# A change to a kernel

A Trainium2 kernel in raw Bass. Each change is traced through the code before it is run; then its result is given, and at the end why.

## The inputs

From the reference program:

~~~python
kernel_name = 'mk_audio_tower_d2_tok_audfeat768_r4_9f91c8'
~~~

The reference program's inputs, by name, type and shape:

~~~text
x: float32 [32, 750, 192]
L0_attn_Wq: float32 [192, 64]
L0_attn_Wk: float32 [192, 64]
L0_attn_Wv: float32 [192, 192]
L0_attn_Wf: float32 [192, 64]
L0_attn_bf: float32 [64]
L0_attn_Wo: float32 [192, 192]
L0_attn_gamma: float32 [192]
L0_attn_beta: float32 [192]
L0_ffn_router_w: float32 [192, 8]
L0_ffn_w_gate: float32 [8, 192, 192]
L0_ffn_w_up: float32 [8, 192, 192]
L0_ffn_w_down: float32 [8, 192, 192]
L0_ffn_ws_gate: float32 [192, 768]
L0_ffn_ws_up: float32 [192, 768]
L0_ffn_ws_down: float32 [768, 192]
L0_ffn_sg_w: float32 [192, 1]
L0_ffn_sg_b: float32 [1]
L1_attn_Wq: float32 [192, 192]
L1_attn_bq: float32 [192]
L1_attn_Wk: float32 [192, 192]
L1_attn_bk: float32 [192]
L1_attn_Wv: float32 [192, 192]
L1_attn_bv: float32 [192]
L1_attn_Wo: float32 [192, 192]
L1_attn_bo: float32 [192]
L1_ffn_in_weight: float32 [768, 192]
L1_ffn_in_bias: float32 [768]
L1_ffn_out_weight: float32 [768, 192]
~~~

## The kernel

This version passes the check below. Parts that the changes do not touch are left out, as marked.

~~~python
from contextlib import ExitStack
import concourse.bass as bass
from concourse import mybir
ALU = mybir.AluOpType
ACT = mybir.ActivationFunctionType
AX = mybir.AxisListType
F32 = mybir.dt.float32
F16 = mybir.dt.float16
BF16 = mybir.dt.bfloat16
I32 = mybir.dt.int32
U32 = mybir.dt.uint32
EXP_LN = "natural_log_exp_and_others"
GELU = "gelu_and_others"
RMAX = bass.bass_isa.ReduceOp.max
P = 128
HALF = 64
NT = 3
N = NT * P
D = 192
M0 = 64
E0 = 8
HS0 = 768 // P
HT1 = 768 // P
NH = 12
DH = D // NH
NG = NH // 2
LOG2E = 1.4426950408889634
BITS = float(1 << 23)
ROUND = 1.5 * BITS
MAXSCALE = 64.0
# ... lines 31 to 36 stand in the diff
C_R = C_V + D
RW = 16
# ... lines 39 to 44 left out
NTAB = 64
# ... lines 46 to 68 left out
    def __init__(self, sem, per_batch, base=0):
        self.sem, self.per_batch, self.base = sem, per_batch, base
    def nth(self, b, k=None):
        return b * self.per_batch + (self.base + self.per_batch if k is None else self.base + k)
# ... lines 73 to 75 left out
def room(batches):
    return batches * N + TILE
def tower(nc, x, w_a, w_b, we_a, we_b, w_down_e, wq_a, wq_b, w_down0, w_out1, w_o, consts, params, out):
    B, S, _ = x.shape
    LAST = (S - 4 * P + 1) // 2
    CAPR = room(B)
    NTILE = 2 * B * N // TILE + E0
    base_dram = nc.dram_tensor("base_scratch", (B, P, NT, D), F32).ap()
# ... lines 84 to 92 stand in the diff
    with ctx:
        def sb(name, shape, dt=F32):
            return ctx.enter_context(nc.sbuf_tensor(name, shape, dt))
        based = []
        def sig(name, per_batch=1, base=0):
            made = Signal(ctx.enter_context(nc.semaphore(name)), per_batch, base)
            if base:
                based.append(made)
            return made
        passed = ctx.enter_context(nc.semaphore("passed"))
        def stand(eng):
            eng.sem_inc(passed, 1)
        def live(b):
            return not isinstance(b, int) or 0 <= b < B
# ... lines 107 to 110 left out
        wo = sb("wo", [P, 5, D])
# ... lines 112 to 123 left out
        xsT_a = sb("xsT_a", [P, N])
        xsT_b = sb("xsT_b", [P, N])
        prob = sb("prob", [P, NT, P])
        probT = sb("probT", [P, NT, P])
# ... lines 128 to 138 left out
        rstds = [sb(n, [P, NT]) for n in ("rstd_0", "rstd_1", "rstd_2")]
        st, mv, var_eps, rstd = sts[0], mvs[0], vars_[0], rstds[0]
# ... lines 141 to 147 stand in the diff
        forget = sb("forget", [P, N])
        decay = sb("decay", [P, N])
# ... lines 150 to 169 left out
        place = sb("place", [P, NT, E0])
        placed = sb("placed", [P, NT, 2, E0])
# ... lines 172 to 180 stand in the diff
        absmax = sb("absmax", [P, 2])
        stat3 = sb("stat3", [P, B * NT, 2])
# ... lines 183 to 186 left out
        qnat = sb("qnat", [P, NT, 2 * P], F16)
        qT = [sb(n, [P, 2, N], F16)[:] for n in ("qT_0", "qT_1")]
# ... lines 189 to 204 left out
        nm = [sb("nm_a", [P, NT, 2, 3, GA], F16), sb("nm_b", [P, NT, 2, 3, NG - GA], F16)]
        rows = [hnT_a[:].bitcast(F16)[0:6 * GA, 0:N], hnT_a[:].bitcast(F16)[0:6 * (NG - GA), N:2 * N]]
        mvq = sb("mvq", [P, NT, 2])
        rstdq = sb("rstdq", [P, NT])
        qx = xn3
# ... lines 210 to 219 stand in the diff
        x_tile = [silu[:].rearrange("p a n -> p (a n)").bitcast(F16).rearrange("p (a n) -> p a n", n=TILE),
                  ffx[:].rearrange("p b a n -> p (b a n)")[:, 0:3 * TILE].rearrange("p (a n) -> p a n", n=TILE)]
# ... lines 222 to 224 left out
        s_tile = [[flat_stack[:, (2 * p + c) * TILE:(2 * p + c + 1) * TILE] for c in range(2)] for p in range(2)]
        h_tile = [[flat_gu[:, (2 * p + c) * TILE:(2 * p + c + 1) * TILE] for c in range(2)] for p in range(2)]
        tile_i = sb("tile_i", [P, NTAB], I32)
        weight_i = sb("weight_i", [P, NTAB], I32)
        down_i = sb("down_i", [P, NTAB], I32)
        tail_i = sb("tail_i", [P, E0], I32)
        count = sb("count", [P, E0])
        ntile = sb("ntile", [P, E0])
# ... lines 233 to 238 stand in the diff
        first = sb("first", [P, NTAB])
        passed_by = sb("passed_by", [P, NTAB])
# ... lines 241 to 251 left out
        ps = ctx.enter_context(nc.psum_tensor("ps", [P, 8, 512], F32))
# ... lines 253 to 263 left out
        def cols(t, k=1):
            return slice(t * P, (t + k) * P)
# ... lines 266 to 274 left out
        def tokens_stationary(out_, act, c, m, t, first=True):
# ... lines 276 to 279 left out
        CH = 1152
# ... lines 281 to 293 left out
        def staged(n, k):
            at, wide = (flat_stack, CH) if n % 2 == 0 else (flat_gu, CH) if n < EX0 else (flat_hid, XW)
# ... lines 296 to 301 left out
        with nc.Block() as block:
            @block.sync
            def _(sp):
                sp.dma_start(cst[:], consts).then_inc(s_const.sem, 16)
                sp.dma_start(par[:], params).then_inc(s_const.sem, 16)
                sp.dma_start(wo[:], w_o).then_inc(s_const.sem, 16)
                sp.wait_ge(s_const.sem, s_const.nth(0))
            @block.vector
            def _(dve):
                dve.wait_ge(s_const.sem, s_const.nth(0))
                nc.vector.tensor_copy(id16[:], ident).then_inc(passed, 1)
                nc.vector.tensor_tensor(ahead[:], mask, ident, ALU.subtract).then_inc(passed, 1)
                nc.vector.tensor_scalar(neg_bf[:], par[:, V_BF:V_BF + 1], -1.0, None, ALU.mult).then_inc(passed, 1)
                nc.vector.tensor_scalar(neg_sg[:], par[:, V_SG:V_SG + 1], -1.0, None, ALU.mult).then_inc(passed, 1)
                nc.vector.tensor_copy(filled[:], cst[:, K_CAP:K_CAP + E0]).then_inc(passed, 1)
                nc.vector.memset(absmax[:], 0.0).then_inc(passed, 1)
                nc.vector.memset(everyone[:], 1.0).then_inc(passed, 1)
                nc.vector.memset(largest[:], 0.0).then_inc(passed, 1)
                for p in range(2):
                    nc.vector.tensor_scalar(mark[p][:, :, :, 0], cst[:, K_OWN:K_OWN + 2 * NT].rearrange("p (t i) -> p t i", i=2),
                                            float(2 * N * (p - 2)), None, ALU.add).then_inc(passed, 1)
                for e in range(2 * E0):
                    last = nc.vector.tensor_scalar(nobody[:, e, :, 0], cst[:, K_NONE:K_NONE + 4], float(2 * B * N + e * TILE),
                                                   None, ALU.add)
                last.then_inc(passed, 1)
# ... lines 327 to 332 stand in the diff
                nc.gpsimd.memset(nothing[:], 0.0).then_inc(passed, 1)
                nc.gpsimd.memset(neghalf[:], -0.5).then_inc(passed, 1)
                nc.gpsimd.memset(prob[:], 0.0).then_inc(passed, 1)
                nc.gpsimd.memset(vals[:, :, D:D + 1], 1.0).then_inc(passed, 1)
# ... lines 337 to 375 left out
        xh_ready = sig("xh_ready", 4)
        xh_stored = sig("xh_stored", 16)
# ... lines 378 to 383 left out
        pos_step = sig("pos_step", 5)
        scattered = sig("scattered", 2 * NT * 16)
# ... lines 386 to 392 stand in the diff
        silu_ready = sig("silu_ready", HS0)
# ... lines 394 to 406 left out
        with nc.Block() as block:
            @block.sync
            def _(sp):
# ... lines 410 to 425 left out
                def transpose_rows(r, p):
# ... lines 427 to 433 stand in the diff
                    stand(sp)
                    sp.dma_start_transpose(ffx[:, p], x16_dram[p]).then_inc(fx_landed.sem, 16)
# ... lines 436 to 471 left out
                load_chunk(11)
# ... lines 473 to 480 stand in the diff
                for b in range(TAIL, B + 1):
                    step(b, b % 2)
                sp.wait_ge(base_stored.sem, base_stored.nth(B - 1))
                sp.wait_ge(blanked.sem, blanked.nth(0, 2 * E0 * 16))
            @block.gpsimd
            def _(pool):
                def split_rows(r, p):
                    pool.wait_ge(xn_ready[2].sem, xn_ready[2].nth(r))
                    if live(r - 2):
                        pool.wait_ge(scattered.sem, scattered.nth(r - 2))
                        pool.wait_ge(xh_stored.sem, xh_stored.nth(r - 2))
                    stand(pool)
                    nc.gpsimd.tensor_copy(xh[p][:, :, 0:P], xn3[:, :, 0:P]).then_inc(xh_ready.sem, 1)
                    nc.gpsimd.tensor_copy(xh[p][:, :, 2 * P:2 * P + HALF], xn3[:, :, P:D]).then_inc(xh_ready.sem, 1)
                    pool.wait_ge(xh_ready.sem, xh_ready.nth(r, 2))
                    nc.gpsimd.tensor_tensor(xh[p][:, :, P:2 * P], xn3[:, :, 0:P], xh[p][:, :, 0:P],
                                            ALU.subtract).then_inc(xh_ready.sem, 1)
                    nc.gpsimd.tensor_tensor(xh[p][:, :, 2 * P + HALF:XW], xn3[:, :, P:D], xh[p][:, :, 2 * P:2 * P + HALF],
                                            ALU.subtract).then_inc(xh_ready.sem, 1)
                def front_rstd(b, n):
                    pool.wait_ge(ln_step[n].sem, ln_step[n].nth(b, 2))
                    stand(pool)
                    nc.gpsimd.tensor_scalar(vars_[n][:], mvs[n][:, :, 1], 1e-5, None, ALU.add).then_inc(ln_step[n].sem, 1)
# ... lines 504 to 544 stand in the diff
                    step(b, b % 2)
                with pool.Fori(1, TAIL, 2) as b:
                    step(b, 1)
                    step(b + 1, 0)
# ... lines 549 to 555 stand in the diff
                    for t in range(NT):
                        last = nc.tensor.transpose(bank[0][:, cols(t)], src[:, t, 0:P], ident)
                    last.then_inc(done.sem, 1)
                    for t in range(NT):
                        last = nc.tensor.transpose(bank[1][0:HALF, cols(t)], src[:, t, P:D], ident)
# ... lines 561 to 657 left out
                def shared_out(o, t):
                    pe.wait_ge(hid_ready.sem, hid_ready.nth(o))
                    if live(o + 1):
                        pe.wait_ge(pos_step.sem, pos_step.nth(o + 1))
# ... lines 662 to 724 left out
            def _(act):
                def weights_high(n):
                    act.wait_ge(s_stage[n % 2].sem, s_stage[n % 2].nth(n // 2))
                    for k, (_, hi, _, _) in enumerate(chunks[n]):
                        nc.scalar.activation(hi, staged(n, k), ACT.Copy).then_inc(s_hi.sem, 1)
                def copy_segments(q):
                    act.wait_ge(xsT_psum.sem, xsT_psum.nth(q, 1))
                    nc.scalar.activation(xsT_a[:], F[0][:, 0:N], ACT.Copy).then_inc(xsT_ready.sem, 1)
# ... lines 733 to 738 left out
                def copy_segment_weights(s):
                    act.wait_ge(probT_psum.sem, probT_psum.nth(s))
                    nc.scalar.activation(probT[:], F[1][:, 0:N].rearrange("p (t n) -> p t n", t=NT),
                                         ACT.Copy).then_inc(probT_ready.sem, 1)
# ... lines 743 to 763 left out
                def copy_linear_scores(l):
# ... lines 765 to 767 left out
                    nc.scalar.activation(att[:, 1, cols(2)], L[1][:, cols(1)], ACT.Copy).then_inc(att_off.sem, 1)
# ... lines 769 to 826 left out
            def _(dve):
# ... lines 828 to 830 left out
                def weights_low(n):
                    for k, (_, hi, lo, rows_) in enumerate(chunks[n]):
                        dve.wait_ge(s_hi.sem, s_hi.nth(n, k + 1))
                        nc.vector.tensor_tensor(lo, staged(n, k)[rows_], hi[rows_], ALU.subtract).then_inc(s_lo.sem, 1)
# ... lines 835 to 850 left out
                def split_low(s):
                    dve.wait_ge(x_hi.sem, x_hi.nth(s, 1))
                    nc.vector.tensor_tensor(attn_x[1][:], F[0][:, 0:N], attn_x[0][:], ALU.subtract).then_inc(x_lo.sem, 1)
                    dve.wait_ge(x_hi.sem, x_hi.nth(s, 2))
                    nc.vector.tensor_tensor(attn_x[2][HALF:P], F[1][0:HALF, 0:N], attn_x[2][0:HALF],
                                            ALU.subtract).then_inc(x_lo.sem, 1)
                def copy_segments(q):
                    dve.wait_ge(xsT_psum.sem, xsT_psum.nth(q, 2))
                    nc.vector.tensor_copy(xsT_b[0:HALF], F[1][0:HALF, 0:N]).then_inc(xsT_ready.sem, 1)
                def segment_shift(s):
# ... lines 861 to 863 left out
                    for c, r in enumerate(halves):
                        dve.wait_ge(seg_step.sem, seg_step.nth(s, c + 1))
                        nc.vector.tensor_tensor(prob[r, :, r], S0[r, :, r],
                                                rowmax[r].unsqueeze(2).broadcast_to([HALF, NT, HALF]),
                                                ALU.subtract).then_inc(shifted0.sem, 1)
# ... lines 869 to 901 left out
                def mask_linear_scores(l):
                    dve.wait_ge(att_psum.sem, att_psum.nth(l))
                    for j in range(NT):
                        src = L[0][:, cols(0)] if j == 0 else L[1][:, cols(2 * (j - 1))]
                        nc.vector.tensor_tensor(att[:, j, cols(j)], src, mask, ALU.mult).then_inc(att_diag.sem, 1)
# ... lines 907 to 916 left out
                def scale_and_shift(l):
                    dve.wait_ge(xnT_psum[1].sem, xnT_psum[1].nth(l, 2))
                    nc.vector.tensor_scalar(hnT_b[0:HALF], L[1][0:HALF, 0:N], par[0:HALF, V_GB:V_GB + 1],
                                            par[0:HALF, V_BB:V_BB + 1], ALU.mult, ALU.add).then_inc(hnT_ready.sem, 1)
# ... lines 921 to 927 left out
                def top_two(r):
# ... lines 929 to 943 left out
                    nc.vector.tensor_tensor(gexp[:, :, 0], top[:, :, 1], top[:, :, 0], ALU.subtract).then_inc(topf_ready.sem, 1)
# ... lines 945 to 951 left out
                def positions(r, p):
# ... lines 953 to 959 stand in the diff
                    nc.vector.tensor_tensor(filled[:], filled[:], TOTAL, ALU.add).then_inc(pos_step.sem, 1)
                    nc.vector.tensor_tensor(placed[:], hot[:], place[:].unsqueeze(2).broadcast_to([P, NT, 2, E0]),
                                            ALU.mult).then_inc(pos_step.sem, 1)
                    dve.wait_ge(pos_step.sem, pos_step.nth(r, 3))
                    nc.vector.tensor_reduce(pos_f[:], placed[:], AX.X, ALU.add).then_inc(pos_step.sem, 1)
                    dve.wait_ge(pos_step.sem, pos_step.nth(r, 4))
                    nc.vector.tensor_copy(pos_i[p][:], pos_f[:]).then_inc(pos_step.sem, 1)
                def gate_weights(b, p):
                    dve.wait_ge(gexp_ready.sem, gexp_ready.nth(b))
# ... lines 969 to 975 stand in the diff
                    dve.wait_ge(gate_step.sem, gate_step.nth(b, 2))
                    nc.vector.tensor_scalar(gden[:, :, 1], grec[p][:, :, 1], -1.0, 1.0, ALU.mult, ALU.add).then_inc(gate_step.sem, 1)
                    dve.wait_ge(gate_step.sem, gate_step.nth(b, 3))
                    nc.vector.tensor_tensor(mark[p][:, :, 0, 1], grec[p][:, :, 0], gden[:, :, 1], ALU.mult).then_inc(gate_step.sem, 1)
                    dve.wait_ge(gate_step.sem, gate_step.nth(b, 4))
                    nc.vector.tensor_tensor(mark[p][:, :, 1, 1], mark[p][:, :, 0, 1], gexp[:, :, 0], ALU.mult).then_inc(gate_step.sem, 1)
# ... lines 982 to 1068 left out
        mark_landed = [sig("mark_even_landed", 16), sig("mark_odd_landed", 16)]
        owner_ready = sig("owner_ready", 2)
        xr_landed = [sig("x_even_landed", 16), sig("x_odd_landed", 16)]
# ... lines 1072 to 1075 left out
        silu1_ready = sig("silu1_ready", 4)
        hid1_ready = sig("hid1_ready", 4)
# ... lines 1078 to 1084 stand in the diff
            def _(sp):
                def load_rows(k, p):
                    if not isinstance(k, int) or k >= 1:
# ... lines 1088 to 1106 stand in the diff
                load_marks(0, 0)
                load_marks(0, 1)
# ... lines 1109 to 1118 left out
            def _(pool):
                def send_rows(k, p):
                    pool.wait_ge(mark_landed[p].sem, mark_landed[p].nth(k))
# ... lines 1122 to 1124 left out
                    nc.gpsimd.tensor_copy(owner[p][:], mark_tile[p][:, :, 0]).then_inc(owner_ready.sem, 1)
# ... lines 1126 to 1128 left out
                    for c in range(4):
                        to = bass.IndirectOffsetOnAxis(ap=owner[p][:, c:c + 1], axis=0)
                        nc.gpsimd.indirect_dma_start(yt_dram[:, :], to, y_tile[p][:, c, :], None).then_inc(y_sent[p].sem, 16)
                for p in range(2):
                    nc.gpsimd.memset(h_tile[p][1][0:HALF], 0.0).then_inc(half_clear.sem, 1)
# ... lines 1134 to 1141 left out
            def _(pe):
                def gates(k, p):
                    pe.wait_ge(xr_landed[p].sem, xr_landed[p].nth(k))
# ... lines 1145 to 1175 left out
            def _(act):
                def silus(k, p):
# ... lines 1178 to 1182 left out
                    nc.scalar.activation(s_tile[p][1][lower], MT[p][0:HALF], ACT.Silu).then_inc(silu1_ready.sem, 1)
                def copy_rows(k, p):
                    act.wait_ge(y_psum.sem, y_psum.nth(k, p + 1))
                    act.wait_ge(mark_landed[p].sem, mark_landed[p].nth(k))
                    if not isinstance(k, int) or k >= 1:
                        act.wait_ge(y_sent[p].sem, y_sent[p].nth(k - 1))
# ... lines 1189 to 1195 stand in the diff
                silus(1, 0)
                copy_rows(0, 1)
# ... lines 1198 to 1207 left out
            def _(dve):
# ... lines 1209 to 1262 left out
                with dve.Fori(1, NPAIR) as k:
# ... lines 1264 to 1271 stand in the diff
        h3_ready = sig("h3_ready")
# ... lines 1273 to 1280 left out
        with nc.Block() as block:
# ... lines 1282 to 1304 left out
            def _(pool):
# ... lines 1306 to 1309 left out
                def last_norm(c, p):
# ... lines 1311 to 1317 left out
                    nc.gpsimd.tensor_copy(stat3[:, bass.ds(c * NT, NT), :], mv3[p][:]).then_inc(stat_kept.sem, 1)
                    nc.gpsimd.tensor_copy(rstd3[:, bass.ds(c * NT, NT)], inv3[p][:]).then_inc(stat_kept.sem, 1)
# ... lines 1320 to 1329 left out
            def _(act):
                def centre(c, k, p):
                    act.wait_ge(ln3_stat.sem, ln3_stat.nth(c))
                    nc.scalar.activation(minus[p][:], mv3[p][:, :, 0], ACT.Copy, scale=-1.0).then_inc(centred_ready.sem, 1)
# ... lines 1334 to 1390 left out
        Q = [ps[:, 4, 0:N], ps[:, 5, 0:N]]
# ... lines 1392 to 1415 left out
        max_ready = sig("max_ready", NH * NT)
# ... lines 1417 to 1422 left out
        sT_psum = sig("sT_psum", NH * NT)
        p_ready = sig("p_ready", NH * NT)
# ... lines 1425 to 1431 stand in the diff
        hbo_ready = sig("hbo_ready", base=1)
# ... lines 1433 to 1449 left out
        with nc.Block() as block:
# ... lines 1451 to 1539 left out
            def _(pool):
                def statistics(b):
                    pool.wait_ge(xq_ready.sem, xq_ready.before(b))
                    stand(pool)
                    nc.gpsimd.tensor_copy(mvq[:], stat3[:, bass.ds(b * NT, NT), :]).then_inc(stat_ready.sem, 1)
                    nc.gpsimd.tensor_copy(rstdq[:], rstd3[:, bass.ds(b * NT, NT)]).then_inc(stat_ready.sem, 1)
# ... lines 1546 to 1550 left out
                def split(b, i):
                    pool.wait_ge(full_ready.sem, full_ready.nth(b, i + 1))
                    pool.wait_ge(parts_stored.sem, parts_stored.before(b))
                    stand(pool)
                    nc.gpsimd.tensor_copy(hi16[i], full[i]).then_inc(hi_ready.sem, 1)
                    pool.wait_ge(hi_ready.sem, hi_ready.nth(b, i + 1))
                    nc.gpsimd.tensor_tensor(lo16[i], full[i], hi16[i], ALU.subtract).then_inc(lo_ready.sem, 1)
                def maxima_parts(b, c):
# ... lines 1559 to 1570 left out
                    nc.gpsimd.tensor_tensor(nmr[:, :, :, g], nmf[:, :, :, g], nm[c][:, :, :, 0, :],
                                            ALU.subtract).then_inc(nm_step.sem, 1)
                    pool.wait_ge(nm_step.sem, nm_step.nth(b, k + 3))
                    stand(pool)
                    nc.gpsimd.tensor_copy(nm[c][:, :, :, 1, :], nmr[:, :, :, g]).then_inc(nm_step.sem, 1)
                    pool.wait_ge(nm_step.sem, nm_step.nth(b, k + 4))
                    nc.gpsimd.tensor_tensor(nm[c][:, :, :, 2, :], nmr[:, :, :, g], nm[c][:, :, :, 1, :],
                                            ALU.subtract).then_inc(nm_step.sem, 1)
                def deviation(f):
                    pool.wait_ge(ln4_stat.sem, ln4_stat.nth(f))
                    stand(pool)
# ... lines 1582 to 1616 stand in the diff
                    nc.gpsimd.memset(stacks[par_], 0.0).then_inc(cleared2.sem, 1)
# ... lines 1618 to 1621 left out
                for i in range(3):
                    split(0, i)
# ... lines 1624 to 1633 left out
            def _(pe):
# ... lines 1635 to 1689 left out
                def weigh_values(b, par_, s, first):
# ... lines 1691 to 1694 left out
                    if m == 0 and (j >= 2 or not first):
                        pe.wait_ge(ct_free.sem, ct_free.nth(b, j - 1))
                    ct = CT[(par_ + j) % 2]
                    for k in range(4):
                        at = (4 * j + k) * 2 * DH
                        last = nc.tensor.matmul(ct[k * 32:k * 32 + 32], v1[par_][m][:, at:at + 2 * DH],
                                                pT[(4 * s + k) % 12].bitcast(F32), start=m == 0, stop=m == NT - 1)
                    last.then_inc(pv_done.sem, 1)
# ... lines 1703 to 1712 stand in the diff
                    for t in range(NT):
                        last = nc.tensor.transpose(Q[q][:, cols(t)], xn[:, t, 0:P], ident)
                    last.then_inc(xn4T_psum.sem, 1)
                    for t in range(NT):
                        last = nc.tensor.transpose(Q[1 - q][0:HALF, cols(t)], xn[:, t, P:D], ident)
                    last.then_inc(xn4T_psum.sem, 1)
                def ffn_in(f, i, q):
# ... lines 1720 to 1724 left out
                    weights_stationary(Q[q], ffn_x, C_IN + i * P, P).then_inc(in_psum.sem, 1)
# ... lines 1726 to 1847 left out
            def _(act):
                def copy_quant(b, par_, q):
                    act.wait_ge(qT_psum.sem, qT_psum.nth(b))
                    nc.scalar.activation(qT[par_].rearrange("p c n -> p (c n)"), Q16[q][:, 0:2 * N],
                                         ACT.Copy).then_inc(qT_ready.sem, 1)
# ... lines 1853 to 1865 left out
                def split_high(f, q):
                    act.wait_ge(xn4T_psum.sem, xn4T_psum.nth(f, 1))
                    nc.scalar.activation(ffn_x[0][:], Q[q], ACT.Copy).then_inc(x4_hi.sem, 1)
                    act.wait_ge(xn4T_psum.sem, xn4T_psum.nth(f, 2))
                    nc.scalar.activation(ffn_x[2][0:HALF], Q[1 - q][0:HALF], ACT.Copy).then_inc(x4_hi.sem, 1)
# ... lines 1871 to 1876 left out
                def copy_rows(b, c, q):
                    act.wait_ge(nmT_psum.sem, nmT_psum.nth(b, c + 1))
                    nc.scalar.activation(rows[c], Q16[q][0:rows[c].shape[0], 0:N], ACT.Copy).then_inc(rows_ready.sem, 1)
# ... lines 1880 to 1929 left out
            def _(dve):
                def quantise(b, k):
# ... lines 1932 to 1945 left out
                    if k == 3:
                        dve.wait_ge(xq_ready.sem, xq_ready.nth(b, 3))
                        nc.vector.tensor_scalar(qnat[:, :, 0:D], qx[:], ROUND, None, ALU.subtract).then_inc(qnat_ready.sem, 1)
                        nc.vector.tensor_scalar(qnat[:, :, D:2 * P], qx[:, :, P:D], ROUND, None,
                                                ALU.subtract).then_inc(qnat_ready.sem, 1)
# ... lines 1951 to 1964 left out
                C3 = ctt[:].rearrange("p (c i) -> p c i", i=32)
                def context_inverse(b, par_, j, first):
                    if j > 0 or not first:
                        dve.wait_ge(cx_ready.sem, cx_ready.nth(b, j))
                    dve.wait_ge(pv_done.sem, pv_done.nth(b, 3 * j + 3))
                    nc.vector.transpose(ctt[:], CT[(par_ + j) % 2]).then_inc(ct_free.sem, 1)
                    dve.wait_ge(ct_free.sem, ct_free.nth(b, j + 1))
                    nc.vector.reciprocal(sinv[:], C3[:, :, DH]).then_inc(cx_step.sem, 1)
                def context(b, j, first):
# ... lines 1974 to 1984 stand in the diff
                    if c == 0:
                        dve.wait_ge(hbo_ready.sem, hbo_ready.nth(f))
                    nc.vector.tensor_tensor(h4[par_][:, t0:t1, :], Q[q][:, 0:(t1 - t0) * D].rearrange("p (t d) -> p t d", d=D),
# ... lines 1988 to 2004 left out
                def split_low(f, q):
                    dve.wait_ge(x4_hi.sem, x4_hi.nth(f, 1))
                    nc.vector.tensor_tensor(ffn_x[1][:], Q[q], ffn_x[0][:], ALU.subtract).then_inc(x4_lo.sem, 1)
                    dve.wait_ge(x4_hi.sem, x4_hi.nth(f, 2))
                    nc.vector.tensor_tensor(ffn_x[2][HALF:P], Q[1 - q][0:HALF], ffn_x[2][0:HALF],
                                            ALU.subtract).then_inc(x4_lo.sem, 1)
                def add_ffn(e, par_, t, q):
# ... lines 2012 to 2014 left out
                    nc.vector.tensor_tensor(ho[:, t, :], Q[q][:, 0:D], h4[par_][:, t, :], ALU.add).then_inc(ho_ready.sem, 1)
                def step(b, par_, first, attn, nxt, n3, f, e):
                    q0, q1 = par_, 1 - par_
                    for s in range(NS):
                        for k in range(4):
# ... lines 2020 to 2023 left out
                            if k == 1 and s == 1 and f is not None:
# ... lines 2025 to 2032 stand in the diff
                                add_attention(f, 1 - par_, 1, q1)
                                norm_statistics(f, 1 - par_)
                            if k == 3 and s == 3:
                                if attn:
                                    context_inverse(b, par_, 0, first)
                                if e is not None:
                                    add_ffn(e, par_, 1, q0)
                            if k == 1 and s == 4:
                                if attn:
                                    context(b, 0, first)
# ... lines 2043 to 2050 stand in the diff
                                    add_ffn(e, par_, 2, q0)
                                if nxt:
# ... lines 2053 to 2059 left out
                                quantise(b + 3, 1)
                            if k == 3 and s == 6 and attn:
# ... lines 2062 to 2069 stand in the diff
                                quantise(b + 3, 3)
                dve.wait_ge(allmax_ready.sem, allmax_ready.nth(0))
# ... lines 2072 to 2104 left out
def kernel(x, L0_attn_Wq, L0_attn_Wk, L0_attn_Wv, L0_attn_Wf, L0_attn_bf, L0_attn_Wo, L0_attn_gamma, L0_attn_beta,
# ... lines 2106 to 2111 left out
    def f(a):
        return np.asarray(a)
# ... lines 2114 to 2116 left out
    cols = [f(L0_attn_Wq), f(L0_attn_Wk), f(L0_attn_Wf), f(L0_attn_Wf), f(L0_attn_Wv), f(L0_ffn_router_w),
# ... lines 2118 to 2129 left out
    def stack(w):
        w = f(w)
        return w.reshape(w.shape[0], NH, DH).transpose(0, 2, 1).reshape(w.shape[0], D)
    def three(q, k):
        return np.concatenate([q[:, 0:P], q[:, P:D], k[:, P:D], k[:, 0:P]], axis=1)
    wq_a, wq_b = rows(np.concatenate([three(stack(L1_attn_Wq), stack(L1_attn_Wk)), f(L1_attn_Wv)], axis=1))
    def tiles(w):
        return np.ascontiguousarray(f(w).reshape(-1, P, D).transpose(1, 0, 2))
    w_down0 = tiles(L0_ffn_ws_down)
    w_out1 = tiles(L1_ffn_out_weight)
# ... lines 2140 to 2146 stand in the diff
    consts[:, K_MASK:K_MASK + P] = r[None, :] >= r[:, None]
    consts[:, K_SGN] = np.where(r < M0, -1, 1)
    consts[:, K_MAXROW] = np.where((r % HALF >= 3 * DH) & (r % HALF < 3 * DH + 3), MAXSCALE, 0)
# ... lines 2150 to 2170 left out
        args.append(nc.dram_tensor(name, a.shape, mybir.dt.from_np(a.dtype), kind="ExternalInput").ap())
# ... lines 2172 to 2175 left out
~~~

## The check

Each version is built for the chip and then run in the instruction-level simulator with its race detector on. The run must end, and the outputs must be finite and agree with the reference within bounds. A version can fail by a data race, a semaphore race, a deadlock, NaN or inf, wrong values, a read of memory that it has not written, or a refusal by the build. The simulator fills memory that was never written with NaN and refuses most reads of bytes that still belong to an earlier tile.

## Change 1, to the kernel above

~~~diff
--- before.py
+++ after.py
@@ -31,6 +31,7 @@
 TILE = 4 * P
 XW = 3 * P
 EW = 4 * XW
+XP = XW + 32
 C_QK = 0
 C_F = C_QK + 2 * M0
 C_V = C_F + 2 * M0
@@ -84,9 +85,9 @@
     h2_dram = nc.dram_tensor("h2_scratch", (B, P, NT, D), F32).ap()
     h3_dram = nc.dram_tensor("h3_scratch", (B, P, NT, D), F32).ap()
     x16_dram = nc.dram_tensor("x16_scratch", (2, N, XW), F16).ap()
-    xg_dram = nc.dram_tensor("routed_x_scratch", (E0 * CAPR + E0 * TILE, XW), F16).ap()
+    xi_dram = nc.dram_tensor("routed_x_scratch", (E0 * CAPR + E0 * TILE, XP // 2), I32).ap()
+    xg_dram = xi_dram.bitcast(F16)
     yt_dram = nc.dram_tensor("routed_y_scratch", (2 * B * N + 2 * E0 * TILE, D), F32).ap()
-    mark_dram = nc.dram_tensor("routed_mark_scratch", (E0 * CAPR + E0 * TILE, 2), F32).ap()
     parts_dram = nc.dram_tensor("parts_scratch", (2, 2, 3, D, N), F16).ap()
     rows_dram = [nc.dram_tensor(name, (6 * g, N), F16).ap() for name, g in (("rows_a_scratch", GA), ("rows_b_scratch", NG - GA))]
     ctx = ExitStack()
@@ -141,7 +142,11 @@
         xn = sb("xn", [P, NT, D])
         xn3 = sb("xn3", [P, NT, D])
         attn_x = [sb(n, [P, N], F16)[:] for n in ("attn_xa_hi", "attn_xa_lo", "attn_xb")]
-        xh = [sb("xh_even", [P, NT, XW], F16), sb("xh_odd", [P, NT, XW], F16)]
+        rows_out = [sb("rows_even", [P, NT, 2, XP], F16), sb("rows_odd", [P, NT, 2, XP], F16)]
+        xh = [w[:, :, 0, 0:XW] for w in rows_out]
+        rows_int = [w[:].rearrange("p t i c -> p (t i c)").bitcast(I32).rearrange("p (t i c) -> p t i c", t=NT, i=2) for w in rows_out]
+        mark = [w[:].rearrange("p t i c -> p (t i c)").bitcast(F32).rearrange("p (t i c) -> p t i c", t=NT, i=2)[:, :, :, XW // 2:XW // 2 + 2]
+                for w in rows_out]
         ffx = sb("ffx", [P, 2, 3, N], F16)
         ffn_xs = [[ffx[:, p, j, :] for j in range(3)] for p in range(2)]
         ffn_x = ffn_xs[0]
@@ -172,9 +177,9 @@
         pos_f = sb("pos_f", [P, NT, 2])
         pos_i = [sb("pos_even", [P, NT, 2], U32), sb("pos_odd", [P, NT, 2], U32)]
         filled = sb("filled", [P, E0])
-        mark = [sb("mark_even", [P, NT, 2, 2]), sb("mark_odd", [P, NT, 2, 2])]
         nothing = sb("nothing", [P, 4, XW], F16)
         nobody = sb("nobody", [P, 2 * E0, 4, 2])
+        nobody16 = nobody[:].rearrange("p e k c -> p (e k c)").bitcast(F16).rearrange("p (e k c) -> p e k c", e=2 * E0, k=4)
         silu = sb("silu", [P, 2, N])
         gu = sb("gu", [P, HS0, N])
         hid = sb("hid", [P, 3, N])
@@ -210,10 +215,8 @@
         pT = [big[:, n * N:(n + 1) * N].bitcast(I32) for n in range(12)]
         ctt = qd
         sinv = sb("sinv", [P, NH])
-        cxT = [w.bitcast(F16)[:, 0:N] for w in (xsT_a[:], xsT_b[:], probT[:].rearrange("p t n -> p (t n)"))]
-        cx16 = sb("cx16", [P, NH, 2 * DH], F16)
+        cxT = [xsT_a[:], xsT_b[:], probT[:].rearrange("p t n -> p (t n)")]
         act6 = [hid[:, j, :] for j in range(3)] + [att[:, j, :] for j in range(3)]
-        wo_hi, wo_lo = xh[0], xh[1]
         hbo = h2
         h4 = [sb("h4", [P, NT, D]), xs]
         ho = sb("ho", [P, NT, D])
@@ -233,6 +236,7 @@
         until = sb("until", [P, E0])
         shift = sb("shift", [P, E0])
         mark_tile = [sb("mark_tile_even", [P, 4, 2]), sb("mark_tile_odd", [P, 4, 2])]
+        mark_tile16 = [w[:].rearrange("p k c -> p (k c)").bitcast(F16).rearrange("p (k c) -> p k c", k=4) for w in mark_tile]
         owner = [sb("owner_even", [P, 4], U32), sb("owner_odd", [P, 4], U32)]
         expert = sb("expert", [P, NTAB])
         scaled = sb("scaled", [P, 2, NTAB])
@@ -327,6 +331,8 @@
                 nc.vector.memset(nobody[:, :, :, 1], 0.0).then_inc(passed, 1)
             @block.gpsimd
             def _(pool):
+                for padded in (rows_out[0][:, :, :, XW + 4:XP], rows_out[1][:, :, :, XW + 4:XP]):
+                    nc.gpsimd.memset(padded, 0.0).then_inc(passed, 1)
                 for padded in (xs, xsT_b, qd, kd, hnT_b):
                     nc.gpsimd.memset(padded[:], 0.0).then_inc(passed, 1)
                 nc.gpsimd.memset(ones[:], 1.0).then_inc(passed, 1)
@@ -386,7 +392,7 @@
         gexp_ready = sig("gexp_ready", 2)
         gate_step = sig("gate_step", 5)
         own_ready = sig("own_ready")
-        marked = sig("marked", 2 * NT * 16)
+        xh_copied = sig("xh_copied", 16)
         blanked = sig("blanked", 4 * E0 * 16)
         g_psum = sig("g_psum", HS0)
         u_psum = sig("u_psum", HS0)
@@ -427,7 +433,10 @@
                     sp.wait_ge(xh_ready.sem, xh_ready.nth(r))
                     if live(r - 1):
                         sp.wait_ge(fx_landed.sem, fx_landed.nth(r - 1))
-                    sp.dma_start(x16_dram[p].rearrange("(t p) c -> p t c", p=P), xh[p][:]).then_inc(xh_stored.sem, 16)
+                    sp.dma_start(x16_dram[p].rearrange("(t p) c -> p t c", p=P), xh[p]).then_inc(xh_stored.sem, 16)
+                    if live(r - 1):
+                        sp.wait_ge(xh_copied.sem, xh_copied.nth(r - 1))
+                    sp.dma_start(rows_out[p][:, :, 1, 0:XW], xh[p]).then_inc(xh_copied.sem, 16)
                     if live(r - 2):
                         sp.wait_ge(u_psum.sem, u_psum.nth(r - 2))
                     sp.wait_ge(xh_stored.sem, xh_stored.nth(r))
@@ -473,8 +482,8 @@
                 step(0, 0)
                 for e in range(E0):
                     r = slice(E0 * CAPR + e * TILE, E0 * CAPR + (e + 1) * TILE)
-                    sp.dma_start(xg_dram[r, :].rearrange("(p k) c -> p k c", k=4), nothing[:]).then_inc(blanked.sem, 16)
-                    sp.dma_start(mark_dram[r, :].rearrange("(p k) c -> p k c", k=4), nobody[:, E0 + e]).then_inc(blanked.sem, 16)
+                    sp.dma_start(xg_dram[r, 0:XW].rearrange("(p k) c -> p k c", k=4), nothing[:]).then_inc(blanked.sem, 16)
+                    sp.dma_start(xg_dram[r, XW:XW + 4].rearrange("(p k) c -> p k c", k=4), nobody16[:, E0 + e]).then_inc(blanked.sem, 16)
                 with sp.Fori(1, TAIL, 2) as b:
                     step(b, 1)
                     step(b + 1, 0)
@@ -504,41 +513,31 @@
                     pool.wait_ge(ln_step[n].sem, ln_step[n].nth(b, 3))
                     nc.gpsimd.tensor_tensor(rstds[n][:], vars_[n][:], neghalf[:], ALU.pow).then_inc(ln_step[n].sem, 1)
                 def scatter(b, p):
-                    pool.wait_ge(pos_step.sem, pos_step.nth(b))
-                    pool.wait_ge(xh_ready.sem, xh_ready.nth(b))
-                    if live(b - 1):
-                        pool.wait_ge(scattered.sem, scattered.nth(b - 1))
-                    stand(pool)
-                    for t in range(NT):
-                        for i in range(2):
-                            to = bass.IndirectOffsetOnAxis(ap=pos_i[p][:, t, i:i + 1], axis=0)
-                            nc.gpsimd.indirect_dma_start(xg_dram[:, :], to, xh[p][:, t, :], None).then_inc(scattered.sem, 16)
-                def mark_rows(b, p):
                     if live(b - 2):
-                        pool.wait_ge(marked.sem, marked.nth(b - 2))
+                        pool.wait_ge(scattered.sem, scattered.nth(b - 2))
                     stand(pool)
                     nc.gpsimd.tensor_scalar(mark[p][:, :, :, 0], mark[p][:, :, :, 0], float(4 * N), None,
                                             ALU.add).then_inc(own_ready.sem, 1)
                     pool.wait_ge(own_ready.sem, own_ready.nth(b))
+                    pool.wait_ge(pos_step.sem, pos_step.nth(b))
                     pool.wait_ge(gate_step.sem, gate_step.nth(b))
+                    pool.wait_ge(xh_copied.sem, xh_copied.nth(b))
                     if live(b - 1):
-                        pool.wait_ge(marked.sem, marked.nth(b - 1))
+                        pool.wait_ge(scattered.sem, scattered.nth(b - 1))
                     stand(pool)
                     for t in range(NT):
                         for i in range(2):
                             to = bass.IndirectOffsetOnAxis(ap=pos_i[p][:, t, i:i + 1], axis=0)
-                            nc.gpsimd.indirect_dma_start(mark_dram[:, :], to, mark[p][:, t, i, :], None).then_inc(marked.sem, 16)
+                            nc.gpsimd.indirect_dma_start(xi_dram[:, :], to, rows_int[p][:, t, i, :], None).then_inc(scattered.sem, 16)
                 def step(b, p):
                     if live(b + 1):
                         split_rows(b + 1, 1 - p)
                     if live(b + 3):
                         front_rstd(b + 3, 0)
-                    if live(b):
-                        scatter(b, p)
                     if live(b + 2):
                         front_rstd(b + 2, 1)
                     if live(b):
-                        mark_rows(b, p)
+                        scatter(b, p)
                     if live(b + 2):
                         front_rstd(b + 2, 2)
                 for b in range(FIRST, 1):
@@ -549,7 +548,6 @@
                 for b in range(TAIL, B + 1):
                     step(b, b % 2)
                 pool.wait_ge(scattered.sem, scattered.nth(B - 1))
-                pool.wait_ge(marked.sem, marked.nth(B - 1))
             @block.tensor
             def _(pe):
                 def transposes(bank, src, done):
@@ -953,7 +951,6 @@
                     dve.wait_ge(rank_psum.sem, rank_psum.nth(r))
                     if live(r - 2):
                         dve.wait_ge(scattered.sem, scattered.nth(r - 2))
-                        dve.wait_ge(marked.sem, marked.nth(r - 2))
                     nc.vector.tensor_tensor(place[:], RANK.rearrange("p (t e) -> p t e", t=NT),
                                             filled[:].unsqueeze(1).broadcast_to([P, NT, E0]), ALU.add).then_inc(pos_step.sem, 1)
                     dve.wait_ge(pos_step.sem, pos_step.nth(r, 1))
@@ -969,7 +966,7 @@
                     if live(b - 1):
                         dve.wait_ge(base_ready.sem, base_ready.nth(b - 1))
                     if live(b - 2):
-                        dve.wait_ge(marked.sem, marked.nth(b - 2))
+                        dve.wait_ge(scattered.sem, scattered.nth(b - 2))
                     nc.vector.tensor_scalar(gden[:], gexp[:], 1.0, None, ALU.add).then_inc(gate_step.sem, 1)
                     dve.wait_ge(gate_step.sem, gate_step.nth(b, 1))
                     nc.vector.reciprocal(grec[p][:], gden[:]).then_inc(gate_step.sem, 1)
@@ -1078,7 +1075,6 @@
         y_psum = sig("y_psum", 2)
         y_ready = sig("y_ready", 2)
         y_sent = [sig("y_even_sent", 64), sig("y_odd_sent", 64)]
-        wo_split = sig("wo_split", 2)
         NPAIR = NTILE // 2
         with nc.Block() as block:
             @block.sync
@@ -1088,19 +1084,19 @@
                         sp.wait_ge(m1_psum.sem, m1_psum.nth(k - 1, p + 1))
                     stand(sp)
                     at = sp.value_load(tile_i[0:1, bass.ds(k * 2 + p, 1)], min_val=0, max_val=E0 * CAPR + (E0 - 1) * TILE)
-                    sp.dma_start_transpose(x_tile[p], xg_dram[bass.ds(at, TILE), :]).then_inc(xr_landed[p].sem, 16)
+                    sp.dma_start_transpose(x_tile[p], xg_dram[bass.ds(at, TILE), 0:XW]).then_inc(xr_landed[p].sem, 16)
                 def load_marks(k, p):
                     if not isinstance(k, int) or k >= 1:
                         sp.wait_ge(y_ready.sem, y_ready.nth(k - 1, p + 1))
                         sp.wait_ge(owner_ready.sem, owner_ready.nth(k - 1, p + 1))
                     stand(sp)
                     at = sp.value_load(tile_i[0:1, bass.ds(k * 2 + p, 1)], min_val=0, max_val=E0 * CAPR + (E0 - 1) * TILE)
-                    sp.dma_start(mark_tile[p][:], mark_dram[bass.ds(at, TILE), :].rearrange("(p k) c -> p k c", k=4)).then_inc(mark_landed[p].sem, 16)
+                    sp.dma_start(mark_tile16[p], xg_dram[bass.ds(at, TILE), XW:XW + 4].rearrange("(p k) c -> p k c", k=4)).then_inc(mark_landed[p].sem, 16)
                 sp.wait_ge(table_step.sem, table_step.nth(0))
                 for e in range(E0):
                     at = sp.value_load(tail_i[0:1, e:e + 1], min_val=0, max_val=E0 * CAPR - TILE)
-                    sp.dma_start(xg_dram[bass.ds(at, TILE), :].rearrange("(p k) c -> p k c", k=4), nothing[:]).then_inc(blanked.sem, 16)
-                    sp.dma_start(mark_dram[bass.ds(at, TILE), :].rearrange("(p k) c -> p k c", k=4), nobody[:, e]).then_inc(blanked.sem, 16)
+                    sp.dma_start(xg_dram[bass.ds(at, TILE), 0:XW].rearrange("(p k) c -> p k c", k=4), nothing[:]).then_inc(blanked.sem, 16)
+                    sp.dma_start(xg_dram[bass.ds(at, TILE), XW:XW + 4].rearrange("(p k) c -> p k c", k=4), nobody16[:, e]).then_inc(blanked.sem, 16)
                 sp.wait_ge(blanked.sem, blanked.nth(0))
                 load_rows(0, 0)
                 load_rows(0, 1)
@@ -1189,7 +1185,6 @@
                     for c in range(4):
                         last = nc.scalar.activation(y_tile[p][:, c, :], Y4[:, c, 0:D], ACT.Copy, scale=mark_tile[p][:, c, 1:2])
                     last.then_inc(y_ready.sem, 1)
-                nc.scalar.activation(wo_hi[:, :, 0:D], wo[:, 2:5, :], ACT.Copy).then_inc(wo_split.sem, 1)
                 silus(0, 0)
                 silus(0, 1)
                 copy_rows(0, 0)
@@ -1264,8 +1259,6 @@
                     k = Batch(k)
                     hidden(k, 0)
                     hidden(k, 1)
-                dve.wait_ge(wo_split.sem, wo_split.nth(0, 1))
-                nc.vector.tensor_tensor(wo_lo[:, :, 0:D], wo[:, 2:5, :], wo_hi[:, :, 0:D], ALU.subtract).then_inc(wo_split.sem, 1)
         y_landed = [sig("y_even_landed", 16), sig("y_odd_landed", 16)]
         base_landed = [sig("base_even", 16), sig("base_odd", 16)]
         part_ready = sig("part_ready")
@@ -1425,7 +1418,6 @@
         pv_done = sig("pv_done", NS)
         ct_free = sig("ct_free", NT)
         cx_step = sig("cx_step", 2 * NT)
-        cx_split = sig("cx_split", 2 * NT)
         cx_ready = sig("cx_ready", NT)
         wo1_psum = sig("wo1_psum", 2)
         res_landed = sig("res_landed", 16)
@@ -1582,35 +1574,20 @@
                     nc.gpsimd.tensor_scalar(var_eps[:], mv[:, :, 1], 1e-5, None, ALU.add).then_inc(ln4_rstd.sem, 1)
                     pool.wait_ge(ln4_rstd.sem, ln4_rstd.nth(f, 1))
                     nc.gpsimd.tensor_tensor(rstd[:], var_eps[:], neghalf[:], ALU.pow).then_inc(ln4_rstd.sem, 1)
-                def split_context(b, j):
-                    pool.wait_ge(cx_step.sem, cx_step.nth(b, 2 * j + 2))
-                    c32 = ctt[:].rearrange("p (c i) -> p c i", i=2 * DH)[:, :, 0:DH]
-                    stand(pool)
-                    nc.gpsimd.tensor_copy(cx16[:, :, 0:DH], c32).then_inc(cx_split.sem, 1)
-                    pool.wait_ge(cx_split.sem, cx_split.nth(b, 2 * j + 1))
-                    nc.gpsimd.tensor_tensor(cx16[:, :, DH:2 * DH], c32, cx16[:, :, 0:DH], ALU.subtract).then_inc(cx_split.sem, 1)
                 def step(b, attn, nxt, n2, n3, f):
                     if attn:
                         maxima_parts(b, 1)
                     if f is not None:
                         add_bias(f)
                     if n2:
-                        split(b + 2, 0)
-                    if f is not None:
-                        split_context(f, 2)
-                    if n2:
-                        for i in range(1, 3):
+                        for i in range(3):
                             split(b + 2, i)
                     if f is not None:
                         deviation(f)
-                    if attn:
-                        split_context(b, 0)
                     if n3:
                         statistics(b + 3)
                     if nxt:
                         maxima_parts(b + 1, 0)
-                    if attn:
-                        split_context(b, 1)
                 nc.gpsimd.partition_all_reduce(allmax[:], absmax[:, 0:1], P, RMAX).then_inc(allmax_ready.sem, 1)
                 statistics(0)
                 for par_ in range(2):
@@ -1703,10 +1680,9 @@
                 def project_out(f, first, end, q):
                     pe.wait_ge(cx_ready.sem, cx_ready.nth(f))
                     for t in range(first, end):
-                        o = Q[q][:, (t - first) * D:(t - first + 1) * D]
                         for j in range(NT):
-                            nc.tensor.matmul(o, cxT[j][:, cols(t)], wo_hi[:, j, 0:D], start=j == 0, stop=False)
-                            last = nc.tensor.matmul(o, cxT[j][:, cols(t)], wo_lo[:, j, 0:D], start=False, stop=j == NT - 1)
+                            last = nc.tensor.matmul(Q[q][:, (t - first) * D:(t - first + 1) * D], cxT[j][:, cols(t)],
+                                                    wo[:, 2 + j, :], start=j == 0, stop=j == NT - 1)
                     last.then_inc(wo1_psum.sem, 1)
                 def norm_transposes(f, q):
                     pe.wait_ge(xn4_ready.sem, xn4_ready.nth(f))
@@ -1974,11 +1950,10 @@
                     dve.wait_ge(cx_step.sem, cx_step.nth(b, 2 * j + 1))
                     nc.vector.tensor_tensor(C3[:, :, 0:DH], C3[:, :, 0:DH], sinv[:].unsqueeze(2).broadcast_to([P, NH, DH]),
                                             ALU.mult).then_inc(cx_step.sem, 1)
-                def turn_context(b, j, first):
-                    dve.wait_ge(cx_split.sem, cx_split.nth(b, 2 * j + 2))
+                    dve.wait_ge(cx_step.sem, cx_step.nth(b, 2 * j + 2))
                     if j == 0 and not first:
                         dve.wait_ge(wo1_psum.sem, wo1_psum.nth(b - 1))
-                    nc.vector.transpose(cxT[j], cx16[:].rearrange("p c i -> p (c i)")).then_inc(cx_ready.sem, 1)
+                    nc.vector.transpose(cxT[j], ctt[:]).then_inc(cx_ready.sem, 1)
                 def add_attention(f, par_, c, q):
                     t0, t1 = (0, 2) if c == 0 else (2, NT)
                     dve.wait_ge(wo1_psum.sem, wo1_psum.nth(f, c + 1))
@@ -2025,8 +2000,6 @@
                                 context(f, 2, False)
                             if k == 3 and s == 1 and e is not None:
                                 add_ffn(e, par_, 0, q0)
-                            if k == 1 and s == 2 and f is not None:
-                                turn_context(f, 2, False)
                             if k == 3 and s == 2 and f is not None:
                                 add_attention(f, 1 - par_, 0, q0)
                             if k == 1 and s == 3 and f is not None:
@@ -2043,8 +2016,6 @@
                                 if nxt:
                                     scale_values(b + 1, 1 - par_, 0, q1)
                             if k == 3 and s == 4:
-                                if attn:
-                                    turn_context(b, 0, first)
                                 if f is not None:
                                     normalise(f, 1 - par_)
                                 if e is not None:
@@ -2062,8 +2033,6 @@
                                 context_inverse(b, par_, 1, first)
                             if k == 1 and s == 7 and attn:
                                 context(b, 1, first)
-                            if k == 3 and s == 7 and attn:
-                                turn_context(b, 1, first)
                             if k == 3 and s == 7 and n3:
                                 quantise(b + 3, 2)
                             if k == 1 and s == 8 and n3:
@@ -2140,7 +2109,7 @@
     w_o = np.zeros((P, 5, D), np.float32)
     w_o[:, 0], w_o[0:HALF, 1] = f(L0_attn_Wo)[0:P], f(L0_attn_Wo)[P:D]
     for j in range(NT):
-        w_o[:, 2 + j].reshape(4, 2, DH, D)[:] = f(L1_attn_Wo)[j * HALF:(j + 1) * HALF].reshape(4, 1, DH, D)
+        w_o[:, 2 + j].reshape(4, 2, DH, D)[:, 0] = f(L1_attn_Wo)[j * HALF:(j + 1) * HALF].reshape(4, DH, D)
     r = np.arange(P)
     consts = np.zeros((P, KCOLS), np.float32)
     consts[:, K_ID:K_ID + P] = np.eye(P)
~~~

### Trace

1. Hunks in diff order.
   - `XP = XW + 32` is 416.
   - `xi_dram` is I32 with 208 columns. `xg_dram` is its F16 view with 416 columns. `mark_dram` goes.
   - `rows_out` is [P,3,2,416] F16. `xh`, `rows_int` and `mark` become views of it.
   - The F16 views `nobody16` and `mark_tile16` are added.
   - `cxT` becomes fp32 over all of xsT_a, xsT_b and probT. `cx16`, `wo_hi` and `wo_lo` go.
   - Pool memsets columns 388:416.
   - Semaphore `xh_copied` replaces `marked`, and SP gains an SBUF-to-SBUF copy.
   - Blanking DMAs are split at column 384.
   - `scatter` absorbs `mark_rows` and moves after `front_rstd(b + 2, 1)`.
   - DVE waits on `marked` go or become `scattered`.
   - `load_rows` and `load_marks` read columns of xg_dram.
   - `wo_split`, `cx_split`, `split_context` and `turn_context` go. `context` does the second transpose itself.
   - `project_out` uses fp32 `wo`. `w_o` fills only the first 16 of each 32 rows.

2. Space. The row buffers grow from 2304 to 4992 B per partition each, +5376 in all. The old marks free 96 B and cx16 frees 12·32·2 = 768 B. The net is +4512 B. The full SBUF total cannot be formed from the printed lines.

3. View geometry. One row slot is 832 B. `mark` is fp32 columns 192:194, which is F16 384:388, directly after the 384 x columns. The memset covers 388:416. `rows_int` has 208 words per slot. `nobody16` has 16·4·4 = 256 F16 from 128 fp32, and `mark_tile16` has 16 from 8. All agree.

4. Is every scattered byte written first?
   - Slot 0, columns 0:384: four pool instructions in `split_rows`.
   - Slot 1: the SP copy.
   - Mark column 0: the first block's `tensor_scalar`.
   - Mark column 1: the two last multiplies of `gate_weights`.
   - Pad: the memset.

   `scatter` waits for `own_ready`, `pos_step`, `gate_step` and `xh_copied` of b. The removed `xh_ready` wait is carried by SP, which waits `xh_ready.nth(r)` (four increments) before the copy. Closed.

5. Reuse two batches on.
   - Batch 2 uses the buffers of batch 0. `split_rows(2)` waits `scattered.nth(0)` = 96, and six DMAs of 16 give 96. Pool had already waited for `xh_copied` of batch 0.
   - SP rewrites slot 1 only after `xh_ready` of batch 2, so after those scatters.
   - DVE rewrites mark column 1 after `scattered.nth(b - 2)`. Pool adds 4N to column 0 after the same wait.
   - Column 0 starts at own−4N for p=0, so batch 0 yields own. For p=1 it starts at own−2N, so batch 1 yields own+2N.

6. Can increments of different DMAs meet one wait? The `xh_copied` DMA of r is issued only after `xh_copied.nth(r - 1)`. The scatters of b come after `scattered.nth(b - 1)`. The blanking DMAs share `blanked`, but it is waited only at full counts: 2·8·16 = 256, then 512. Four DMAs per expert are still counted. Closed.

7. Does the new dependence on SP form a cycle? `scatter(b)` needs the copy of b. SP issues it after `fx_landed(b-1)`, hence after `u_psum(b-3)`, and before its own wait on `u_psum(b-2)`. The wait for `gate_step(b)` stood at this place in pool before. `front_rstd(b+2,1)` preceded `mark_rows(b)` already, and `positions(b+2)` already waited on `marked(b)`. `shared_out(o)` needs `pos_step(o+1)`, hence `scattered(o-1)`, hence `u_psum(o-4)`, which is earlier. No cycle shows; SP's `step` itself is left out.

8. Routed tiles. `load_rows` transposes 512 rows of 384 two-byte elements at a pitch of 832 B, which is 26·32. The Trainium skill's DMA page requires HWDGE, an SBUF destination, a 2-byte dtype and a row count that is a multiple of 16. All hold. It speaks of slower non-contiguous sources, not forbidden ones. Tail and spare blanks write 0:384 and 384:388; columns 388:416 of those rows stay unwritten, and neither load reads them.

9. `load_marks` moves fp32 bits through F16 views on both sides. The dtypes match, so there is no cast and the bits survive. A low half of a gate weight can look like an F16 NaN. Whether a DMA is inspected by dtype cannot be read from the code. The consumers read `mark_tile` as fp32.

10. fp32 projection. `ctt` is 12 groups of 32 columns. `context` normalises columns 0:16, and column 16 still holds the sum. After the transpose, rows 16:32 of each 32 meet `w_o` rows that stay zero from `np.zeros`. The host view reshape(4,2,16,D)[:, 0] takes 64 rows as 4×16, which matches. Finite times zero gives zero, so rows 16:32 add nothing; the old duplicated hi+lo rows are not needed because the context is no longer split. Columns 17:32 come from `v1`, whose writer is left out, but they already entered the CT matmul. Both matmul operands are fp32. An output of two tokens is 384 columns, inside one bank.

11. `ctt` and `cxT` reuse. `context_inverse` for j>0 waits `cx_ready.nth(b, j)`, now raised by the transpose that reads `ctt`. `cx_step` counts two per j, six per batch. `cxT[0]` is rewritten only after `wo1_psum.nth(b - 1)`, already met at `add_attention(f, ..., 1, ...)` at s=3 before `context(b, 0)` at s=4. The full-width `cxT` also covers the second halves of xsT_a, xsT_b and probT; no printed line of the last block uses them.

12. Does an earlier `cx_ready` loosen PSUM order? Previously the third `cx_ready` of f came at s=2, k=1, after `add_ffn(e, par_, 0, q0)` at s=1, k=3. Now `context(f, 2, False)` raises it in the slot before that `add_ffn`. `project_out` waits only on `cx_ready.nth(f)` and writes `Q[q]`, and `add_attention(f, 1 - par_, 0, q0)` shows that it uses q0. `add_ffn` reads `Q[q0]`. So the old wait carried the order from `add_ffn` to `project_out`, and the new one does not. Another wait on PE, for `ho_ready` or for tile progress in its step, would have to carry it. The PE step that places `project_out` is left out, so the race is possible, not shown.

13. Other removed waits. Pool's `split_context` waits also delayed `deviation`, `statistics` and `maxima_parts`. `deviation` waits `ln4_stat` and `statistics` waits `xq_ready.before(b)`. The opening of `maxima_parts` is not printed. `wo_split` has no remaining user in the printed code.

14. Weighing. The routing half closes with counts that agree, and the projection arithmetic closes. The riskiest new access is the PE write to `Q[q0]` in step 12: its order against `add_ffn` rests on unprinted PE waits, which makes a data race the leading alternative. Smaller doubts are the 832-byte-pitch transpose, the F16 mark copy and the +4512 B. No fault is certain on the printed lines, so a narrow pass is forecast. For the row buffers, the closing line is `pool.wait_ge(xh_copied.sem, xh_copied.nth(b))`.

Verdict before the run: it passes the check (chance of passing: 58 in 100).

### Result

The version produced NaN or inf.

~~~text
NonfiniteError: nobody has 8 nan elements, 0.390625%
~~~

## Trying a fix

Step 9 found this mechanism. The 2048 elements are one expert's 128·4·4 F16 slice of `nobody16`; the 8 NaNs are low halves of fp32 owner numbers, likely those ending in six one bits. The mark DMAs that go through F16 views, `load_marks` included, get an fp32 view of the same bytes.

~~~diff
--- before.py
+++ after.py
@@ -88,4 +88,5 @@
     xi_dram = nc.dram_tensor("routed_x_scratch", (E0 * CAPR + E0 * TILE, XP // 2), I32).ap()
     xg_dram = xi_dram.bitcast(F16)
+    xf_dram = xi_dram.bitcast(F32)
     yt_dram = nc.dram_tensor("routed_y_scratch", (2 * B * N + 2 * E0 * TILE, D), F32).ap()
     parts_dram = nc.dram_tensor("parts_scratch", (2, 2, 3, D, N), F16).ap()
@@ -180,5 +181,4 @@
         nothing = sb("nothing", [P, 4, XW], F16)
         nobody = sb("nobody", [P, 2 * E0, 4, 2])
-        nobody16 = nobody[:].rearrange("p e k c -> p (e k c)").bitcast(F16).rearrange("p (e k c) -> p e k c", e=2 * E0, k=4)
         silu = sb("silu", [P, 2, N])
         gu = sb("gu", [P, HS0, N])
@@ -237,5 +237,4 @@
         shift = sb("shift", [P, E0])
         mark_tile = [sb("mark_tile_even", [P, 4, 2]), sb("mark_tile_odd", [P, 4, 2])]
-        mark_tile16 = [w[:].rearrange("p k c -> p (k c)").bitcast(F16).rearrange("p (k c) -> p k c", k=4) for w in mark_tile]
         owner = [sb("owner_even", [P, 4], U32), sb("owner_odd", [P, 4], U32)]
         expert = sb("expert", [P, NTAB])
@@ -484,5 +483,5 @@
                     r = slice(E0 * CAPR + e * TILE, E0 * CAPR + (e + 1) * TILE)
                     sp.dma_start(xg_dram[r, 0:XW].rearrange("(p k) c -> p k c", k=4), nothing[:]).then_inc(blanked.sem, 16)
-                    sp.dma_start(xg_dram[r, XW:XW + 4].rearrange("(p k) c -> p k c", k=4), nobody16[:, E0 + e]).then_inc(blanked.sem, 16)
+                    sp.dma_start(xf_dram[r, XW // 2:XW // 2 + 2].rearrange("(p k) c -> p k c", k=4), nobody[:, E0 + e]).then_inc(blanked.sem, 16)
                 with sp.Fori(1, TAIL, 2) as b:
                     step(b, 1)
@@ -1092,10 +1091,10 @@
                     stand(sp)
                     at = sp.value_load(tile_i[0:1, bass.ds(k * 2 + p, 1)], min_val=0, max_val=E0 * CAPR + (E0 - 1) * TILE)
-                    sp.dma_start(mark_tile16[p], xg_dram[bass.ds(at, TILE), XW:XW + 4].rearrange("(p k) c -> p k c", k=4)).then_inc(mark_landed[p].sem, 16)
+                    sp.dma_start(mark_tile[p][:], xf_dram[bass.ds(at, TILE), XW // 2:XW // 2 + 2].rearrange("(p k) c -> p k c", k=4)).then_inc(mark_landed[p].sem, 16)
                 sp.wait_ge(table_step.sem, table_step.nth(0))
                 for e in range(E0):
                     at = sp.value_load(tail_i[0:1, e:e + 1], min_val=0, max_val=E0 * CAPR - TILE)
                     sp.dma_start(xg_dram[bass.ds(at, TILE), 0:XW].rearrange("(p k) c -> p k c", k=4), nothing[:]).then_inc(blanked.sem, 16)
-                    sp.dma_start(xg_dram[bass.ds(at, TILE), XW:XW + 4].rearrange("(p k) c -> p k c", k=4), nobody16[:, e]).then_inc(blanked.sem, 16)
+                    sp.dma_start(xf_dram[bass.ds(at, TILE), XW // 2:XW // 2 + 2].rearrange("(p k) c -> p k c", k=4), nobody[:, e]).then_inc(blanked.sem, 16)
                 sp.wait_ge(blanked.sem, blanked.nth(0))
                 load_rows(0, 0)
~~~

Columns 192:194 of the fp32 view are the eight bytes of F16 columns 384:388, so addresses, counts and semaphores stay as they are, and every mark DMA now shows real fp32 numbers that are finite. No space is added. The failure came early, so later doubts are untested: the transpose at an 832-byte pitch, and the order of `project_out` against `add_ffn` on `Q[q0]`. These keep the chance moderate. Chance of passing: 70 in 100.

The patched version passed the check.

The pass confirms that the F16 reading was the fault. "every mark DMA now shows real fp32 numbers" is false: the scatter sends marks through `rows_int` and `xi_dram` as I32, and needs no fp32 view. The patch moves the same bytes to the same addresses, so it only quiets the check; it gives up no part of the change, and was not run on a chip. No run tested its `load_marks` hunk alone.

## Why change 1 failed

The rule comes from the stated check and the run: the check judges a DMA's elements by the dtype of the view, not by the value that the bytes stand for. Before the change `nobody`, `mark_dram` and `mark_tile` were all fp32, so each mark was inspected as the finite number that it is.

For an owner index from 16384 to 32767 the fp32 mantissa is the integer shifted left by 9. The low half then holds the low seven bits at bits 15 to 9, and six one bits at the end make a full F16 exponent with a non-zero mantissa: one index in 64. The `K_NONE` values are not printed, so this range is likely.

The Trainium skill's DMA page makes copy a memcpy and casts only when dtypes differ, so a chip should be unharmed (not run).

On a chip. Only the checker objects to this; by the code and the pages no harm to the result on a chip follows (not run).

The trace in hindsight. Step 9 met the mechanism and let it go: "A low half of a gate weight can look like an F16 NaN. Whether a DMA is inspected by dtype cannot be read from the code." The stated check fails a version by "NaN or inf", and the change routes its scatter through `rows_int` and I32 `xi_dram` rather than F16 `xg_dram`, a printed hint that F16 might be unsafe for marks. The step looked only at gate weights, not at the owner indices in `nobody16`, whose bit patterns follow from integer arithmetic.

Step 3 checked the sizes of `nobody16` and `mark_tile16` but no bit patterns; its "All agree" is true of the geometry alone. Step 14 ranked the mark copy among smaller doubts, below a PSUM race on `Q[q0]`. The patched version keeps those `project_out` and `add_ffn` lines, and the simulator's race detector raised nothing there. It also keeps the 832-byte-pitch transpose and the buffer sizes. The recounted sums of steps 2, 5 and 6 hold.

To carry over. When a change moves fp32 words through an F16 view, work out the 16-bit halves of the actual values, integer indices included, where the checker looks for NaN by the view's dtype; a view in the words' own fp32, or an integer view, carries the same bytes without that exposure.
